# A change to a kernel

A Trainium2 kernel in raw Bass. Each change is traced through the code before it is run; then its result is given, and at the end why.

## The inputs

From the reference program:

~~~python
kernel_name = 'mk_flamingo_gated_d2_seqx_r8_c8e363'
~~~

The reference program's inputs, by name, type and shape:

~~~text
x: float32 [4, 256, 256]
ctx_1024: float32 [4, 256, 128]
g_xattn: float32 [2]
g_ffn: float32 [2]
L0_xattn_Wq: float32 [128, 128]
L0_xattn_bq: float32 [128]
L0_xattn_Wk: float32 [128, 128]
L0_xattn_bk: float32 [128]
L0_ffn_gate_w: float32 [704, 256]
L0_ffn_up_w: float32 [704, 256]
L0_ffn_down_w: float32 [256, 704]
L0_ffn_gate_s: float32 [704]
L0_ffn_up_s: float32 [704]
L0_ffn_down_s: float32 [256]
L1_xattn_in_proj_w: float32 [256, 128]
L1_xattn_conv_w: float32 [256, 4]
L1_xattn_conv_b: float32 [256]
L1_xattn_x_proj_w: float32 [40, 256]
L1_xattn_dt_proj_w: float32 [256, 8]
L1_xattn_dt_proj_b: float32 [256]
L1_xattn_A_log: float32 [256, 16]
L1_xattn_D: float32 [256]
L1_ffn_Wq: float32 [256, 512]
L1_ffn_keys: float32 [4, 128, 2, 64]
L1_ffn_e_down: float32 [2048, 256]
L1_ffn_e_up: float32 [2048, 256]
~~~

## The kernel

This version passes the check below. Parts that the changes do not touch are left out, as marked.

~~~python
import numpy as np
import concourse.bass as bass
from concourse import mybir
from contextlib import ExitStack
P = 128
B, S, D = 4, 256, 256
CTX = 128
T = B * S
NT = T // P
TB = S // P
DK_F = D // P
INTER = 704
NI = (INTER + P - 1) // P
LAST = INTER - (NI - 1) * P
DI, DS, DC, DR = 256, 16, 4, 8
NC = DI // P
XD = DR + 2 * DS
H, K, DK, NK, E = 4, 8, 64, 128, 2048
ROWS = E // NK
HK = H * K
EPS = 1e-5
NPB = DS // B
UNITS = NPB * NC
SLOTS = 4
PAD = S + DC - 1
GROUPS = P // HK
def build(nc, io, out):
    f32, b16, u32, i32 = mybir.dt.float32, mybir.dt.bfloat16, mybir.dt.uint32, mybir.dt.int32
    ALU, ACT, AX = mybir.AluOpType, mybir.ActivationFunctionType, mybir.AxisListType
    ds = bass.ds
    ctx = ExitStack()
    with ctx:
        def sb(name, shape, dt=f32):
            return ctx.enter_context(nc.sbuf_tensor("sb_" + name, shape, dt))
        def sem(name):
            return ctx.enter_context(nc.semaphore(name))
# ... lines 37 to 48 left out
        A = sb("A", [P, NC * DS])
# ... lines 50 to 53 left out
        e_up = sb("e_up", [P, ROWS, D])
        gains = sb("gains", [P, 4])
# ... lines 56 to 65 left out
        xl = sb("xl", [P, TB, D])
# ... lines 67 to 71 left out
        th = sb("th", [P, 2, S])
        ga = sb("ga", [P, 2, S])
        x2T = sb("x2T", [P, DK_F, S])
        hdn = sb("hdn", [P, NI, S])
        ffn = sb("ffn", [P, TB * D])
        u = sb("u", [P, NC, T])
        delta = sb("delta", [P, NC, T])
        du = sb("du", [P, NC, T])
        xdbl = sb("xdbl", [XD, T])
        y = delta
        arena = sb("arena", [P, 18 * T])
        xpad = arena[:, 0:NC * B * PAD].rearrange("p (c b s) -> p c b s", c=NC, b=B)
        conv = arena[:, 3 * T:5 * T].rearrange("p (c b s) -> p c b s", c=NC, b=B)
        sp_v = arena[:, 5 * T:7 * T].rearrange("p (c t) -> p c t", c=NC)
        sp_e = arena[:, 7 * T:9 * T].rearrange("p (c t) -> p c t", c=NC)
        sp_w = arena[:, 9 * T:11 * T].rearrange("p (c t) -> p c t", c=NC)
        sp_l = arena[:, 11 * T:13 * T].rearrange("p (c t) -> p c t", c=NC)
        sp_i = arena[:, 13 * T:15 * T].rearrange("p (c t) -> p c t", c=NC)
        dA = arena[:, 0:4 * T].rearrange("p (s t) -> p s t", s=SLOTS)
        dBu = arena[:, 4 * T:8 * T].rearrange("p (s t) -> p s t", s=SLOTS)
        hs = arena[:, 8 * T:10 * T].rearrange("p (s t) -> p s t", s=2)
        hc = arena[:, 10 * T:14 * T].rearrange("p (s t) -> p s t", s=SLOTS)
        bbc = arena[:, 14 * T:16 * T].rearrange("p (s t) -> p s t", s=2)
        cbc = arena[:, 16 * T:18 * T].rearrange("p (s t) -> p s t", s=2)
        GT = arena[:, 0:4 * T].rearrange("p (r t) -> p r t", r=ROWS)
        Y = arena[:, 4 * T:12 * T].rearrange("p (s j k) -> p s j k", s=TB, k=NK)
        XW = arena[:, 12 * T:16 * T].rearrange("p (s j g r) -> p s j g r", s=TB, g=GROUPS, r=ROWS)
        sims = du[:, :, :].rearrange("p c t -> p (c t)").rearrange("p (s n k) -> p s n k", s=TB, k=NK)
        xnT = arena[:, 16 * T:16 * T + DK_F * S].rearrange("p (k t) -> p k t", k=DK_F)
        qTp = arena[:, 17 * T:18 * T].rearrange("p (h t) -> p h t", h=H)
        spare = u[:, :, :].rearrange("p c t -> p (c t)")
        sz = spare[:, 0:NC * S].rearrange("p (c s) -> p c s", c=NC)
        yz = spare[:, NC * S:2 * NC * S].rearrange("p (c s) -> p c s", c=NC)
        fin = spare[:, T:T + TB * D].rearrange("p (s d) -> p s d", s=TB)
        onehot1 = spare[:, T + TB * D:T + TB * D + HK * ROWS].rearrange("p (j r) -> p j r", r=ROWS)
        NS = 2 * H
        top = sb("top", [P, NS, K])
        topi = sb("topi", [P, NS, K], u32)
        topf = sb("topf", [P, NS, K])
        cand = sb("cand", [P, H, K, K])
        best = sb("best", [P, H, K])
        pk = sb("pk", [P, H, K], u32)
        pab = sb("pab", [P, 2, HK], u32)
        pabf = sb("pabf", [P, 2 * HK])
# ... lines 116 to 118 left out
        V = sb("V", [P, 3, HK])
        VT = sb("VT", [P, TB, 3, HK])
        WG = sb("WG", [P, HK, GROUPS])
        ps = ctx.enter_context(nc.psum_tensor("ps", [P, 8, 512], f32))
        y_ps = ps[:, 0:4, :].rearrange("p (c h) s -> p c (h s)", c=NC)
        front_ps = y_ps
        T_ps = ps[:, 4, :].rearrange("p (k s) -> p k s", k=2)
        mm_ps = ps[:, 5, :].rearrange("p (k s) -> p k s", k=2)
        down_ps_v = ps[:, 6, :].rearrange("p (k s) -> p k s", k=2)
        out_ps = ps[:, 7, :].rearrange("p (k s) -> p k s", k=2)
        W_ps = ps[:, 0:4, :].rearrange("p b (j g r) -> p (b j) g r", g=GROUPS, r=ROWS)
        scratch = nc.dram_tensor("bc_scratch", [2 * DS, T], f32, kind="Internal").ap()
        ld_x, ld_front, ld_small, ld_attn, ld_ffn = (sem("ld_" + n) for n in ("x", "front", "small", "attn", "ffn"))
        ld_keys, ld_exp = sem("ld_keys"), sem("ld_exp")
        consts_ready, iota_ready, pads_ready = sem("consts_ready"), sem("iota_ready"), sem("pads_ready")
        act_step, pool_step = sem("act_step"), sem("pool_step")
        front_step, attn_step, feed_step, keys_step = (sem(n + "_step") for n in ("front", "attn", "feed", "keys"))
        paired, ld_front2, ld_small2 = sem("paired"), sem("ld_front2"), sem("ld_small2")
        ga_scaled, d_ready, top_step = sem("ga_scaled"), sem("d_ready"), sem("top_step")
# ... lines 138 to 148 left out
        da_ready, dbu_ready, scanned, hc_ready, y_added = (sem(n) for n in (
            "da_ready", "dbu_ready", "scanned", "hc_ready", "y_added"))
        xl_ready, xlT_ps, xlT_ready = sem("xl_ready"), sem("xlT_ps"), sem("xlT_ready")
        qk_ps, qk_ready, e_ps, max_ready, exp_ready = (sem(n) for n in (
            "qk_ps", "qk_ready", "e_ps", "max_ready", "exp_ready"))
        att_ready, attT_ps, attT_ready, xm_ps = (sem(n) for n in ("att_ready", "attT_ps", "attT_ready", "xm_ps"))
        xl2_ready, xl2T_ps, xl2T_ready = sem("xl2_ready"), sem("xl2T_ps"), sem("xl2T_ready")
        gu_ps, gate_act, hdn_ready, down_ps, x2_ready = (sem(n) for n in (
            "gu_ps", "gate_act", "hdn_ready", "down_ps", "x2_ready"))
        y_ready, zl_ready, sz_ready, yz_ready, yzT_ps = (sem(n) for n in (
            "y_ready", "zl_ready", "sz_ready", "yz_ready", "yzT_ps"))
        xn_ready, xnT_ps, xnT_ready = sem("xn_ready"), sem("xnT_ps"), sem("xnT_ready")
        q_ps, q_ready, sim_ps, sim_ready, g_ps, g_ready = (sem(n) for n in (
            "q_ps", "q_ready", "sim_ps", "sim_ready", "g_ps", "g_ready"))
        xw_ready, w_ps, gw_ready, up_ps, fin_ready, stored = (sem(n) for n in (
            "xw_ready", "w_ps", "gw_ready", "up_ps", "fin_ready", "stored"))
        block = ctx.enter_context(nc.Block())
        class Steps:
            def __init__(self, per=0):
                self.per, self.base, self.inner = per, 0, 0
            def begin(self, i):
                self.base, self.inner = i * self.per, 0
            def one(self):
                self.inner += 1
                return 1
            def now(self):
                return self.base + self.inner
            def end(self):
                assert self.inner == self.per, (self.inner, self.per)
        def chunk(i):
            return P if i < NI - 1 else LAST
        @block.sync
        def _(sp):
            sp.dma_start(ctxT[:, 0:T // 2], io["ctxT"][:, 0:T // 2]).then_inc(ld_front, 16)
            sp.dma_start(in_w[:, :], io["in_wT"]).then_inc(ld_front, 16)
            sp.dma_start(ctxT[:, T // 2:T], io["ctxT"][:, T // 2:T]).then_inc(ld_front2, 16)
            sp.dma_start(x[:, :].rearrange("p (t d) -> p t d", d=D),
                         io["x"].rearrange("(t p) d -> p t d", p=P)).then_inc(ld_x, 16)
            sp.dma_start(wqT[:, :], io["wqT"]).then_inc(ld_attn, 16)
            sp.dma_start(wkT[:, :], io["wkT"]).then_inc(ld_attn, 16)
            sp.dma_start(bq[:, :], io["bq"]).then_inc(ld_attn, 16)
            sp.dma_start(bk[:, :], io["bk"]).then_inc(ld_attn, 16)
            sp.dma_start(gate_w[:, :, :], io["gate_wT"].rearrange("(k p) n -> p k n", p=P)).then_inc(ld_ffn, 16)
            sp.dma_start(up_w[:, :, :], io["up_wT"].rearrange("(k p) n -> p k n", p=P)).then_inc(ld_ffn, 16)
            full = (NI - 1) * P
            sp.dma_start(down_w[:, 0:NI - 1, :], io["down_wT"][0:full, :].rearrange("(k p) n -> p k n", p=P)).then_inc(ld_ffn, 16)
            sp.dma_start(down_w[0:LAST, NI - 1, :], io["down_wT"][full:INTER, :]).then_inc(ld_ffn, 16)
            sp.wait_ge(xd_ready, T // 512)
            sp.dma_start(scratch, xdbl[DR:XD, :]).then_inc(xd_stored, 16)
            sp.wait_ge(xd_stored, 16)
            def spread(row_b, row_c, slot):
                sp.dma_start(bbc[:, slot, :], scratch[row_b, :].broadcast_to([P, T])).then_inc(b_loaded[slot], 16)
                sp.dma_start(cbc[:, slot, :], scratch[row_c, :].broadcast_to([P, T])).then_inc(c_loaded[slot], 16)
            sp.wait_ge(delta_ready, NC)
            spread(slice(0, 1), slice(DS, DS + 1), 0)
            spread(slice(1, 2), slice(DS + 1, DS + 2), 1)
            with sp.Fori(0, DS // 2 - 1) as m:
                for slot in range(2):
                    sp.wait_ge(dbu_ready, m * (2 * NC) + NC * (slot + 1))
                    sp.wait_ge(hc_ready, m * (2 * NC) + NC * (slot + 1))
                    spread(ds(m * 2 + 2 + slot, 1), ds(m * 2 + 2 + slot + DS, 1), slot)
            sp.sem_inc(stored, 1)
            with sp.Fori(0, B) as b:
                sp.wait_ge(fin_ready, b + 1)
                sp.dma_start(out.rearrange("(t p) d -> p t d", p=P)[:, ds(b * TB, TB), :], fin).then_inc(stored, 16)
            sp.wait_ge(stored, 16 * B + 1)
        @block.gpsimd
        def _(pool):
            pool.memset(xpad[:, :, :, 0:DC - 1], 0.0).then_inc(pads_ready, 1)
            pool.memset(minus_half[:, :], -0.5).then_inc(pool_step, 1)
            pool.memset(ident[:, :], 0.0).then_inc(pool_step, 1)
            pool.wait_ge(pool_step, 2)
            pool.affine_select(out=ident[:, :], in_=ident[:, :], compare_op=ALU.not_equal, fill=1.0,
                               base=0, pattern=[[-1, P]], channel_multiplier=1).then_inc(consts_ready, 1)
            pool.iota(iota_i[:, :], pattern=[[1, P]], base=0, channel_multiplier=0).then_inc(pool_step, 1)
            pool.wait_ge(pool_step, 3)
            pool.tensor_copy(iota_f[:, :], iota_i[:, :]).then_inc(iota_ready, 1)
            pool.memset(group[:, :], 0.0).then_inc(pool_step, 1)
            pool.wait_ge(pool_step, 4)
            for g in range(GROUPS):
                pool.memset(group[g * HK:g * HK + HK, g:g + 1], 1.0).then_inc(iota_ready, 1)
            pool.wait_ge(iota_ready, 1 + GROUPS)
            def power(first, tiles, n):
                pool.wait_ge(veps_ready, n)
                pool.sem_inc(pool_passed, 1)
                pool.tensor_tensor(rstd[:, ds(first, tiles)], veps[:, ds(first, tiles)], minus_half[:, 0:tiles], ALU.pow)\
                    .then_inc(rstd_ready, 1)
            def times_b(b, k):
                state, c = k // NC, k % NC
                pool.wait_ge(b_loaded[state % 2], b * (NPB // 2 * 16) + 16 * (state // 2 + 1))
                pool.wait_ge(scanned, b * UNITS + k + 1)
                pool.tensor_tensor(dBu[:, k % SLOTS, :], du[:, c, :], bbc[:, state % 2, :], ALU.mult)\
                    .then_inc(dbu_ready, 1)
            def add_pair(b, j):
                k = (j // 2) * SLOTS + j % 2
                pool.wait_ge(hc_ready, b * UNITS + k + NC + 1)
                pool.tensor_tensor(hc[:, k % SLOTS, :], hc[:, k % SLOTS, :], hc[:, (k + NC) % SLOTS, :], ALU.add)\
                    .then_inc(paired, 1)
            power(0, NT, 1)
            pool.wait_ge(rstd_ready, 1)
            pool.wait_ge(du_ready, NC)
            pool.dma_start(wqp[:, :, :], io["wqp"].rearrange("(k p) n -> p k n", p=P)).then_inc(ld_keys, 16)
            pool.dma_start(keysT[:, :, :], io["keysT"].rearrange("p (h k) -> p h k", h=H)).then_inc(ld_keys, 16)
            pool.dma_start(e_down[:, :, :], io["e_downT"].rearrange("(k p) n -> p k n", p=P)).then_inc(ld_exp, 16)
            pool.dma_start(e_up[:, :, :], io["e_up"].rearrange("(r p) n -> p r n", p=P)).then_inc(ld_exp, 16)
            power(0, TB, 2)
            def merged(b, more):
                for k in range(5):
                    times_b(b, k)
                add_pair(b, 0)
                times_b(b, 5)
                add_pair(b, 1)
                if more:
                    power((b + 1) * TB, TB, b * 2 + 3)
                times_b(b, 6)
                times_b(b, 7)
                add_pair(b, 2)
                power(b * TB, TB, b * 2 + (4 if more else 3))
                add_pair(b, 3)
            with pool.Fori(0, B - 1) as b:
                merged(b, True)
            merged(B - 1, False)
            with pool.Fori(0, B) as b:
                power(b * TB, TB, b + 2 * B + 2)
        @block.scalar
        def _(act):
            act.dma_start(conv_w[:, :, :], io["conv_w"].rearrange("(c p) n -> p c n", p=P)).then_inc(ld_small, 16)
            act.dma_start(conv_b[:, :], io["conv_b"]).then_inc(ld_small, 16)
            act.dma_start(xp_w[:, :, :], io["xp_wT"].rearrange("(c p) n -> p c n", p=P)).then_inc(ld_small2, 16)
            act.dma_start(dt_w[:, :], io["dt_wT"]).then_inc(ld_small2, 16)
            for dst, name in ((dt_b, "dt_b"), (Dp, "D")):
                act.dma_start(dst[:, :], io[name]).then_inc(ld_small2, 16)
            act.dma_start(A[:, :].rearrange("p (c n) -> p c n", c=NC),
                          io["A_log"].rearrange("(c p) n -> p c n", p=P)).then_inc(ld_small2, 16)
            act.dma_start(gains[:, :], io["gates"].broadcast_to([P, 4])).then_inc(ld_small2, 16)
            act.dma_start(gate_s[:, :], io["gate_s"]).then_inc(ld_small2, 16)
            act.dma_start(up_s[:, :], io["up_s"]).then_inc(ld_small2, 16)
# ... lines 286 to 297 left out
            act.wait_ge(ld_small2, 16 * 9)
            act.activation(gains[:, :], gains[:, :], ACT.Tanh).then_inc(gains_ready, 1)
            act.activation(A[:, :], A[:, :], ACT.Exp).then_inc(act_step, 1)
            for h in range(T // 512):
                act.wait_ge(xd_ps, h + 1)
                act.copy(xdbl[:, h * 512:h * 512 + 512], ps[0:XD, 4 + h, :]).then_inc(xd_ready, 1)
            act.wait_ge(act_step, 1)
            act.mul(A[:, :], A[:, :], -1.0).then_inc(a_ready, 1)
# ... lines 306 to 312 left out
            def copy_xlT(i):
                act.wait_ge(xlT_ps, i + 1)
                act.copy(xlT[:, :, :], T_ps).then_inc(xlT_ready, 1)
            def copy_qk(i):
                act.wait_ge(qk_ps, i + 1)
                act.activation(qT[:, :], mm_ps[:, 0, :], ACT.Identity, bias=bq[:, :]).then_inc(qk_ready, 1)
                act.activation(kT[:, :], mm_ps[:, 1, :], ACT.Identity, bias=bk[:, :]).then_inc(qk_ready, 1)
            def softmax_exp(i):
                act.wait_ge(max_ready, i + 1)
                for m in range(TB):
                    act.activation(att[:, m, :], mm_ps[:, m, :], ACT.Exp, bias=neg_max[:, m:m + 1],
                                   accum_out=row_sum[:, m:m + 1]).then_inc(exp_ready, 1)
            def copy_attT(i):
                act.wait_ge(attT_ps, i + 1)
                act.copy(attT[:, :, :], T_ps).then_inc(attT_ready, 1)
            def copy_x2T(i):
                act.wait_ge(xl2T_ps, i + 1)
                act.copy(x2T[:, :, :], T_ps).then_inc(xl2T_ready, 1)
# ... lines 331 to 344 left out
            def merged(b, more):
                def decay(k):
                    state, c = k // NC, k % NC
                    act.wait_ge(scanned, b * UNITS + k + 1)
                    act.activation(dA[:, k % SLOTS, :], delta[:, c, :], ACT.Exp,
                                   scale=A[:, ds(b * NPB + (c * DS + state), 1)]).then_inc(da_ready, 1)
                def gate(i):
                    m, s = chunk(i), i % 2
                    act.wait_ge(gu_ps, b * NI + i + 1)
                    if i >= 2:
                        act.wait_ge(hdn_ready, b * NI + i - 1)
                    act.activation(th[0:m, s, :], ps[0:m, 6 + s, 0:S], ACT.Tanh, scale=half_gs[0:m, i:i + 1])\
                        .then_inc(gate_act, 1)
                    act.activation(ga[0:m, s, :], ps[0:m, 6 + s, 0:S], ACT.Copy, scale=half_gs[0:m, i:i + 1])\
                        .then_inc(gate_act, 1)
                if more:
                    copy_xlT(b + 1)
                decay(0)
                decay(1)
                gate(0)
                gate(1)
                if more:
                    copy_qk(b + 1)
                decay(2)
                gate(2)
                decay(3)
                if more:
                    softmax_exp(b + 1)
                gate(3)
                decay(4)
                if more:
                    copy_attT(b + 1)
                gate(4)
                decay(5)
                gate(5)
                decay(6)
                decay(7)
                if more:
                    copy_x2T(b + 1)
            with act.Fori(0, B - 1) as b:
                merged(b, True)
            merged(B - 1, False)
            act.wait_ge(y_added, B * UNITS // 2 + 2)
            for c in range(NC):
                act.copy(y[:, c, :], y_ps[:, c, :]).then_inc(y_ready, 1)
            def gate_act_z(i):
                act.wait_ge(zl_ready, i * TB + TB)
                act.activation(sz, xl[:, :, :], ACT.Silu).then_inc(sz_ready, 1)
            def keys_in(i):
                act.wait_ge(xnT_ps, i + 1)
                act.copy(xnT, T_ps).then_inc(xnT_ready, 1)
                for n in range(2):
                    act.wait_ge(q_ps, i * 2 + n + 1)
                    act.copy(qTp[:, 2 * n:2 * n + 2, :], ps[:, 5 + n, :].rearrange("p (h t) -> p h t", h=2)).then_inc(q_ready, 1)
            def copy_sims(i, s):
                for side in range(2):
                    act.wait_ge(sim_ps, i * 2 * TB + 2 * s + side + 1)
                    act.copy(sims[:, s, side * H:side * H + H, :],
                             ps[:, 5 + side, :].rearrange("p (h k) -> p h k", h=H)).then_inc(sim_ready, 1)
            def experts(b, more):
                if more:
                    gate_act_z(b + 1)
                for n in range(ROWS // 2):
                    act.wait_ge(g_ps, b * (ROWS // 2) + n + 1)
                    act.activation(GT[:, 2 * n:2 * n + 2, :], ps[:, 5 + n % 2, :].rearrange("p (r t) -> p r t", r=2),
                                   ACT.Silu).then_inc(g_ready, 1)
                if more:
                    keys_in(b + 1)
                    copy_sims(b + 1, 0)
                    act.wait_ge(xw_ready, b * TB + TB)
                    copy_sims(b + 1, 1)
            gate_act_z(0)
            keys_in(0)
            copy_sims(0, 0)
            copy_sims(0, 1)
            with act.Fori(0, B - 1) as b:
                experts(b, True)
            experts(B - 1, False)
        @block.vector
        def _(dve):
            front = Steps()
            attn = Steps(3 + 2 * TB)
            feed = Steps(2 + 2 * TB)
            keys = Steps(2 + 2 * TB)
            tops = Steps(31)
            def apart():
                dve.sem_inc(dve_passed, 1)
            def tile(i, n=1):
                return x[:, ds(i * D, n * D)]
            def sums(st, st_step, first, n):
                apart()
                for t in range(n):
                    dve.bn_stats(stats[:, t, :], tile(first + t)).then_inc(st_step, st.one())
                dve.wait_ge(st_step, st.now())
                apart()
                for t in range(n):
                    dve.bn_aggr(mv[:, t, :], stats[:, t, :]).then_inc(st_step, st.one())
                dve.wait_ge(st_step, st.now())
                apart()
                dve.tensor_copy(mean[:, ds(first, n)], mv[:, 0:n, 0]).then_inc(st_step, st.one())
                dve.tensor_scalar(veps[:, ds(first, n)], mv[:, 0:n, 1], EPS, None, ALU.add).then_inc(veps_ready, 1)
            def normed(dst, i, n_rstd, signal):
                dve.wait_ge(rstd_ready, n_rstd)
                for t in range(TB):
                    dve.tensor_scalar(dst[:, t, :], tile(i + t), mean[:, ds(i + t, 1)], rstd[:, ds(i + t, 1)],
                                      ALU.subtract, ALU.mult).then_inc(signal, 1)
            dve.wait_ge(ld_x, 16)
            sums(front, front_step, 0, NT)
            dve.wait_ge(ld_small, 32)
            for c in range(NC):
# ... lines 455 to 457 left out
                for k in range(1, DC):
                    dve.wait_ge(front_step, front.now())
                    ins = dve.scalar_tensor_tensor(conv[:, c], xpad[:, c, :, k:k + S], conv_w[:, c, k:k + 1], conv[:, c],
                                                   ALU.mult, ALU.add)
# ... lines 462 to 481 left out
            def row_max(i):
                dve.wait_ge(e_ps, i + 1)
                dve.tensor_reduce(neg_max[:, :], mm_ps, axis=AX.X, op=ALU.max, negate=True).then_inc(max_ready, 1)
            def normalise(i):
                dve.wait_ge(exp_ready, i * TB + TB)
                dve.reciprocal(row_inv[:, :], row_sum[:, :]).then_inc(attn_step, attn.one())
                dve.wait_ge(attn_step, attn.now())
                for m in range(TB):
                    dve.tensor_scalar(att[:, m, :], att[:, m, :], row_inv[:, m:m + 1], None, ALU.mult).then_inc(att_ready, 1)
            def x1(i):
                dve.wait_ge(xm_ps, i + 1)
                dve.scalar_tensor_tensor(tile(i * TB, TB), ps[:, 5, :], gains[:, 0:1], tile(i * TB, TB),
                                         ALU.mult, ALU.add).then_inc(attn_step, attn.one())
                dve.wait_ge(attn_step, attn.now())
                sums(attn, attn_step, i * TB, TB)
# ... lines 497 to 518 left out
            def merged(b, more):
                def scan(k):
                    dve.wait_ge(da_ready, b * UNITS + k + 1)
                    dve.wait_ge(dbu_ready, b * UNITS + k + 1)
                    if k >= 2:
                        dve.wait_ge(hc_ready, b * UNITS + k - 1)
                    for r in range(B):
                        part_t = slice(r * S, r * S + S)
                        last = dve.tensor_tensor_scan(hs[:, k % 2, part_t], dA[:, k % SLOTS, part_t],
                                                      dBu[:, k % SLOTS, part_t], 0.0, ALU.mult, ALU.add)
                    last.then_inc(scanned, 1)
                def times_c(k):
                    state = k // NC
                    dve.wait_ge(c_loaded[state % 2], b * (NPB // 2 * 16) + 16 * (state // 2 + 1))
                    dve.wait_ge(scanned, b * UNITS + SLOTS + k + 1)
                    dve.wait_ge(y_added, b * (UNITS // 2) + (k // SLOTS) * 2 + k % 2 + 1)
                    dve.tensor_tensor(hc[:, k % SLOTS, :], hs[:, k % 2, :], cbc[:, state % 2, :], ALU.mult)\
                       .then_inc(hc_ready, 1)
                def hidden(i):
                    m, s = chunk(i), i % 2
                    dve.wait_ge(gate_act, b * (2 * NI) + 2 * i + 2)
                    dve.scalar_tensor_tensor(ga[0:m, s, :], th[0:m, s, :], 1.0, ga[0:m, s, :], ALU.add, ALU.mult)\
                       .then_inc(ga_scaled, 1)
                    dve.wait_ge(ga_scaled, b * NI + i + 1)
                    dve.scalar_tensor_tensor(hdn[0:m, i, :], ps[0:m, 6 + s, S:2 * S], up_s[0:m, i:i + 1], ga[0:m, s, :],
                                             ALU.mult, ALU.mult).then_inc(hdn_ready, 1)
# ... lines 545 to 580 left out
                dve.tensor_tensor(ffn[:, :].rearrange("p (t d) -> p t d", d=D), down_ps_v,
                                  dsg[:, :].unsqueeze(1).to_broadcast([P, TB, D]), ALU.mult)\
                    .then_inc(feed_step, feed.one())
                dve.wait_ge(feed_step, feed.now())
                dve.tensor_tensor(tile(b * TB, TB), tile(b * TB, TB), ffn[:, :], ALU.add).then_inc(x2_ready, 1)
                dve.wait_ge(x2_ready, b + 1)
                sums(feed, feed_step, b * TB, TB)
                times_c(7)
                dve.wait_ge(hc_ready, b * UNITS + UNITS)
                dve.wait_ge(feed_step, feed.now())
                feed.end()
            with dve.Fori(0, B - 1) as b:
                merged(b, True)
            merged(B - 1, False)
            def gate_in(i):
                normed(xl, i * TB, 2 * B + 1, zl_ready)
                dve.wait_ge(sz_ready, i + 1)
                dve.tensor_tensor(yz, y[:, :, ds(i * S, S)], sz, ALU.mult).then_inc(yz_ready, 1)
            def x3(i):
                keys.begin(i)
                dve.wait_ge(yzT_ps, i + 1)
                dve.scalar_tensor_tensor(tile(i * TB, TB), ps[:, 4, :], gains[:, 1:2], tile(i * TB, TB),
                                         ALU.mult, ALU.add).then_inc(keys_step, keys.one())
                dve.wait_ge(keys_step, keys.now())
                sums(keys, keys_step, i * TB, TB)
                normed(xl, i * TB, i + 2 * B + 2, xn_ready)
                keys.end()
            def top_keys(i, s):
                tops.begin(i * TB + s)
                dve.wait_ge(sim_ready, i * 2 * TB + 2 * s + 2)
                apart()
                for n in range(NS):
                    dve.max(top[:, n, :], sims[:, s, n, :]).then_inc(top_step, tops.one())
                dve.wait_ge(top_step, tops.now())
                apart()
                for n in range(NS):
                    last = dve.max_index(topi[:, n, :], top[:, n, :], sims[:, s, n, :])
                last.then_inc(top_step, tops.one())
                dve.tensor_tensor(cand[:, :, :, :], top[:, 0:H, :].unsqueeze(3).to_broadcast([P, H, K, K]),
                                  top[:, H:NS, :].unsqueeze(2).to_broadcast([P, H, K, K]), ALU.add)\
                    .then_inc(top_step, tops.one())
                dve.wait_ge(top_step, tops.now())
                apart()
                for h in range(H):
                    dve.max(best[:, h, :], cand[:, h, :, :]).then_inc(top_step, tops.one())
                dve.wait_ge(top_step, tops.now())
                apart()
                for h in range(H):
                    dve.max_index(pk[:, h, :], best[:, h, :], cand[:, h, :, :].rearrange("p a b -> p (a b)"))\
                        .then_inc(top_step, tops.one())
                dve.tensor_copy(topf[:, :, :], topi[:, :, :]).then_inc(top_step, tops.one())
                dve.wait_ge(top_step, tops.now())
                pk_v = pk[:, :, :].rearrange("p h k -> p (h k)")
                dve.tensor_single_scalar(pab[:, 0, :], pk_v, 3, ALU.logical_shift_right)
                dve.tensor_single_scalar(pab[:, 1, :], pk_v, K - 1, ALU.bitwise_and).then_inc(top_step, tops.one())
                dve.wait_ge(top_step, tops.now())
                dve.tensor_copy(pabf[:, :], pab[:, :, :].rearrange("p a n -> p (a n)"))\
                    .then_inc(top_step, tops.one())
# ... lines 639 to 653 left out
                dve.tensor_scalar(V[:, 0, :], picked[:, 0:HK], float(ROWS - 1), None, ALU.min)\
                    .then_inc(top_step, tops.one())
                dve.wait_ge(top_step, tops.now())
                dve.tensor_tensor(V[:, 1, :], picked[:, HK:2 * HK], over[:, :], ALU.max)\
                    .then_inc(top_step, tops.one())
                dve.tensor_scalar(V[:, 2, :], best[:, :, :].rearrange("p h k -> p (h k)"), 0.0, None, ALU.max)\
                    .then_inc(top_step, tops.one())
                dve.wait_ge(top_step, tops.now())
                dve.transpose(VT[:, s].rearrange("p q n -> p (q n)"), V[:, :, :].rearrange("p q n -> p (q n)"))\
                    .then_inc(vt_ready, 1)
# ... lines 664 to 670 left out
                dve.tensor_tensor(Y[:, s], iota_f[:, :].unsqueeze(1).to_broadcast([P, HK, NK]),
                                  VT[:, s, 1, :].unsqueeze(2).to_broadcast([P, HK, NK]), ALU.is_equal)\
                    .then_inc(top_step, tops.one())
                dve.wait_ge(top_step, tops.now())
                dve.tensor_tensor(XW[:, s], onehot1.unsqueeze(2).to_broadcast([P, HK, GROUPS, ROWS]),
                                  WG[:, :, :].unsqueeze(3).to_broadcast([P, HK, GROUPS, ROWS]), ALU.mult)\
                    .then_inc(xw_ready, 1)
                tops.end()
            def weigh(b, s):
                dve.wait_ge(g_ready, b * (ROWS // 2) + ROWS // 2)
                dve.wait_ge(w_ps, b * TB + s + 1)
                mine = GT[:, :, s * P:s * P + P].rearrange("p r (g j) -> p r g j", g=GROUPS)
                dve.tensor_tensor(mine, mine, W_ps.rearrange("p j g r -> p r g j"), ALU.mult)\
                   .then_inc(gw_ready, 1)
            def experts(b, more):
                if more:
                    gate_in(b + 1)
                top_keys(b, 1)
                if more:
                    x3(b + 1)
                weigh(b, 0)
                weigh(b, 1)
                if more:
                    top_keys(b + 1, 0)
                dve.wait_ge(up_ps, b * TB + TB)
                dve.wait_ge(stored, b * 16 + 1)
                dve.scalar_tensor_tensor(fin.rearrange("p s d -> p (s d)"), ps[:, 7, :], gains[:, 3:4], tile(b * TB, TB),
                                         ALU.mult, ALU.add).then_inc(fin_ready, 1)
            dve.wait_ge(y_ready, NC)
            dve.wait_ge(iota_ready, 1 + GROUPS)
            gate_in(0)
            x3(0)
            top_keys(0, 0)
            with dve.Fori(0, B - 1) as b:
                experts(b, True)
            experts(B - 1, False)
        @block.tensor
        def _(pe):
            def turn(dst, src, signal):
                for i in range(2):
                    for j in range(2):
                        last = pe.transpose(dst[:, j, i * P:i * P + P], src[:, i, j * P:j * P + P], ident[:, :])
                last.then_inc(signal, 1)
            pe.wait_ge(ld_front, 32)
            for n in range(2 * NC):
# ... lines 716 to 722 left out
            for h in range(T // 512):
                for c in range(NC):
                    last = pe.matmul(ps[0:XD, 4 + h, :], xp_w[:, c, :], u[:, c, h * 512:h * 512 + 512],
                                     start=(c == 0), stop=(c == NC - 1))
                last.then_inc(xd_ps, 1)
            for n in range(2 * NC):
                c, h = n // 2, n % 2
# ... lines 730 to 733 left out
            def project(i):
                pe.matmul(mm_ps[:, 0, :], wqT[:, :], ctxT[:, ds(i * S, S)], start=True, stop=True)
                pe.matmul(mm_ps[:, 1, :], wkT[:, :], ctxT[:, ds(i * S, S)], start=True, stop=True).then_inc(qk_ps, 1)
            def turn_xl(i):
                pe.wait_ge(xl_ready, i * TB + TB)
                turn(T_ps, xl, xlT_ps)
            def energy(i):
                pe.wait_ge(qk_ready, i * 2 + 2)
                for m in range(TB):
                    last = pe.matmul(mm_ps[:, m, :], qT[:, m * P:m * P + P], kT[:, :], start=True, stop=True)
                last.then_inc(e_ps, 1)
            def turn_att(i):
                pe.wait_ge(att_ready, i * TB + TB)
                pe.wait_ge(xlT_ready, i + 1)
                turn(T_ps, att, attT_ps)
            def mix(i):
                pe.wait_ge(attT_ready, i + 1)
                for l in range(TB):
                    for k in range(TB):
                        last = pe.matmul(mm_ps[:, l, :], xlT[:, k, l * P:l * P + P], attT[:, k, :],
                                         start=(k == 0), stop=(k == TB - 1))
                last.then_inc(xm_ps, 1)
            def turn_x2(i):
                pe.wait_ge(xl2_ready, i * TB + TB)
                turn(T_ps, xl, xl2T_ps)
# ... lines 759 to 774 left out
            def merged(b, more):
                def add_y(j):
                    pe.wait_ge(paired, b * (UNITS // 2) + j + 1)
                    c = j % 2
                    for h in range(2):
                        last = pe.matmul(y_ps[:, c, h * 512:h * 512 + 512], ident[:, :], hc[:, c, h * 512:h * 512 + 512],
                                         start=False, stop=False, skip_group_check=True)
                    last.then_inc(y_added, 1)
                def gate_up(i):
                    m, s = chunk(i), i % 2
                    if i >= 2:
                        pe.wait_ge(hdn_ready, b * NI + i - 1)
                    for n, w in enumerate((gate_w, up_w)):
                        for k in range(DK_F):
                            last = pe.matmul(ps[0:m, 6 + s, n * S:n * S + S], w[:, k, i * P:i * P + m], x2T[:, k, :],
                                             start=(k == 0), stop=(k == DK_F - 1))
                    last.then_inc(gu_ps, 1)
                pe.wait_ge(xl2T_ready, b + 1)
                if more:
                    turn_xl(b + 1)
                gate_up(0)
                gate_up(1)
                if more:
                    project(b + 1)
                gate_up(2)
                if more:
                    energy(b + 1)
                gate_up(3)
                add_y(0)
                if more:
                    turn_att(b + 1)
                gate_up(4)
                add_y(1)
                if more:
                    mix(b + 1)
                gate_up(5)
                pe.wait_ge(hdn_ready, b * NI + NI)
                for t in range(TB):
                    for i in range(NI):
                        m = chunk(i)
                        last = pe.matmul(down_ps_v[:, t, :], hdn[0:m, i, t * P:t * P + P], down_w[0:m, i, :],
                                         start=(i == 0), stop=(i == NI - 1))
                last.then_inc(down_ps, 1)
                if more:
                    turn_x2(b + 1)
                add_y(2)
                add_y(3)
            with pe.Fori(0, B - 1) as b:
                merged(b, True)
            merged(B - 1, False)
            def gate_out(i):
                pe.wait_ge(yz_ready, i + 1)
                turn(T_ps, yz, yzT_ps)
            def scores(i, s):
                for side in range(2):
                    if s:
                        pe.wait_ge(sim_ready, i * 2 * TB + side + 1)
                    half = slice(side * DK, side * DK + DK)
                    for h in range(H):
                        last = pe.matmul(ps[:, 5 + side, h * NK:h * NK + NK], qTp[half, h, s * P:s * P + P],
                                         keysT[half, h, :], start=True, stop=True)
                    last.then_inc(sim_ps, 1)
            def queries(i):
                pe.wait_ge(xn_ready, i * TB + TB)
                turn(T_ps, xl, xnT_ps)
                pe.wait_ge(xnT_ready, i + 1)
                for n in range(2):
                    for h in range(2 * n, 2 * n + 2):
                        for k in range(DK_F):
                            last = pe.matmul(ps[:, 5 + n, (h % 2) * S:(h % 2) * S + S], wqp[:, k, h * P:h * P + P], xnT[:, k, :],
                                             start=(k == 0), stop=(k == DK_F - 1))
                    last.then_inc(q_ps, 1)
                pe.wait_ge(q_ready, i * 2 + 2)
            def down(b, n):
                if n < 2:
                    pe.wait_ge(sim_ready, b * 2 * TB + 2 * TB - 1 + n)
                else:
                    pe.wait_ge(g_ready, b * (ROWS // 2) + n - 1)
                for r in range(2):
                    row = 2 * n + r
                    for k in range(DK_F):
                        last = pe.matmul(ps[:, 5 + n % 2, r * S:r * S + S], e_down[:, k, row * NK:row * NK + NK], xnT[:, k, :],
                                         start=(k == 0), stop=(k == DK_F - 1))
                last.then_inc(g_ps, 1)
            def weights(b, s):
                pe.wait_ge(xw_ready, b * TB + s + 1)
                if s:
                    pe.wait_ge(gw_ready, b * TB + s)
                for j in range(HK):
                    last = pe.matmul(W_ps[:, j].rearrange("p g r -> p (g r)"), Y[:, s, j, :],
                                     XW[:, s, j].rearrange("p g r -> p (g r)"), start=True, stop=True)
                last.then_inc(w_ps, 1)
            def up(b, s):
                pe.wait_ge(gw_ready, b * TB + s + 1)
                for r in range(ROWS):
                    last = pe.matmul(out_ps[:, s, :], GT[:, r, s * P:s * P + P], e_up[:, r, :], start=(r == 0), stop=(r == ROWS - 1))
                last.then_inc(up_ps, 1)
            def experts(b, more):
                for n in range(ROWS // 2):
                    down(b, n)
                    if n == 1 and more:
                        gate_out(b + 1)
                weights(b, 0)
                pe.wait_ge(g_ready, b * (ROWS // 2) + ROWS // 2)
                if more:
                    queries(b + 1)
                    scores(b + 1, 0)
                weights(b, 1)
                if more:
                    scores(b + 1, 1)
                up(b, 0)
                up(b, 1)
            pe.wait_ge(ld_keys, 32)
            pe.wait_ge(ld_exp, 32)
            pe.wait_ge(y_ready, NC)
            gate_out(0)
            queries(0)
            scores(0, 0)
            scores(0, 1)
            with pe.Fori(0, B - 1) as b:
                experts(b, True)
            experts(B - 1, False)
def columns(v, n):
    full = np.zeros((n * P,), v.dtype)
    full[:v.size] = v.reshape(-1)
    return np.ascontiguousarray(full.reshape(n, P).T)
def kernel(**inputs):
# ... lines 902 to 925 left out
    io = {k: nc.dram_tensor(k, v.shape, mybir.dt.float32, kind="ExternalInput").ap() for k, v in arrays.items()}
    out = nc.dram_tensor("out", (T, D), mybir.dt.float32, kind="ExternalOutput").ap()
# ... lines 928 to 931 left out
~~~

## The check

Each version is built for the chip and then run in the instruction-level simulator with its race detector on. The run must end, and the outputs must be finite and agree with the reference within bounds. A version can fail by a data race, a semaphore race, a deadlock, NaN or inf, wrong values, a read of memory that it has not written, or a refusal by the build. The simulator fills memory that was never written with NaN and refuses most reads of bytes that still belong to an earlier tile.

## Change 1, to the kernel above

~~~diff
--- before.py
+++ after.py
@@ -23,6 +23,7 @@
 UNITS = NPB * NC
 SLOTS = 4
 PAD = S + DC - 1
+GATE_BANKS = (4, 7, 0, 1)
 GROUPS = P // HK
 def build(nc, io, out):
     f32, b16, u32, i32 = mybir.dt.float32, mybir.dt.bfloat16, mybir.dt.uint32, mybir.dt.int32
@@ -78,7 +79,6 @@
         delta = sb("delta", [P, NC, T])
         du = sb("du", [P, NC, T])
         xdbl = sb("xdbl", [XD, T])
-        y = delta
         arena = sb("arena", [P, 18 * T])
         xpad = arena[:, 0:NC * B * PAD].rearrange("p (c b s) -> p c b s", c=NC, b=B)
         conv = arena[:, 3 * T:5 * T].rearrange("p (c b s) -> p c b s", c=NC, b=B)
@@ -99,11 +99,10 @@
         sims = du[:, :, :].rearrange("p c t -> p (c t)").rearrange("p (s n k) -> p s n k", s=TB, k=NK)
         xnT = arena[:, 16 * T:16 * T + DK_F * S].rearrange("p (k t) -> p k t", k=DK_F)
         qTp = arena[:, 17 * T:18 * T].rearrange("p (h t) -> p h t", h=H)
-        spare = u[:, :, :].rearrange("p c t -> p (c t)")
-        sz = spare[:, 0:NC * S].rearrange("p (c s) -> p c s", c=NC)
-        yz = spare[:, NC * S:2 * NC * S].rearrange("p (c s) -> p c s", c=NC)
-        fin = spare[:, T:T + TB * D].rearrange("p (s d) -> p s d", s=TB)
-        onehot1 = spare[:, T + TB * D:T + TB * D + HK * ROWS].rearrange("p (j r) -> p j r", r=ROWS)
+        gated = u
+        spare = delta[:, :, :].rearrange("p c t -> p (c t)")
+        fin = spare[:, 0:TB * D].rearrange("p (s d) -> p s d", s=TB)
+        onehot1 = spare[:, T:T + HK * ROWS].rearrange("p (j r) -> p j r", r=ROWS)
         NS = 2 * H
         top = sb("top", [P, NS, K])
         topi = sb("topi", [P, NS, K], u32)
@@ -155,8 +154,7 @@
         xl2_ready, xl2T_ps, xl2T_ready = sem("xl2_ready"), sem("xl2T_ps"), sem("xl2T_ready")
         gu_ps, gate_act, hdn_ready, down_ps, x2_ready = (sem(n) for n in (
             "gu_ps", "gate_act", "hdn_ready", "down_ps", "x2_ready"))
-        y_ready, zl_ready, sz_ready, yz_ready, yzT_ps = (sem(n) for n in (
-            "y_ready", "zl_ready", "sz_ready", "yz_ready", "yzT_ps"))
+        zl_ready, sz_ready, yz_ready, yzT_ps = (sem(n) for n in ("zl_ready", "sz_ready", "yz_ready", "yzT_ps"))
         xn_ready, xnT_ps, xnT_ready = sem("xn_ready"), sem("xnT_ps"), sem("xnT_ready")
         q_ps, q_ready, sim_ps, sim_ready, g_ps, g_ready = (sem(n) for n in (
             "q_ps", "q_ready", "sim_ps", "sim_ready", "g_ps", "g_ready"))
@@ -209,9 +207,11 @@
                     spread(ds(m * 2 + 2 + slot, 1), ds(m * 2 + 2 + slot + DS, 1), slot)
             sp.sem_inc(stored, 1)
             with sp.Fori(0, B) as b:
-                sp.wait_ge(fin_ready, b + 1)
-                sp.dma_start(out.rearrange("(t p) d -> p t d", p=P)[:, ds(b * TB, TB), :], fin).then_inc(stored, 16)
-            sp.wait_ge(stored, 16 * B + 1)
+                for s in range(TB):
+                    sp.wait_ge(fin_ready, b * TB + s + 1)
+                    sp.dma_start(out.rearrange("(t p) d -> p t d", p=P)[:, ds(b * TB + s, 1), :],
+                                 fin[:, s:s + 1, :]).then_inc(stored, 16)
+            sp.wait_ge(stored, 16 * NT + 1)
         @block.gpsimd
         def _(pool):
             pool.memset(xpad[:, :, :, 0:DC - 1], 0.0).then_inc(pads_ready, 1)
@@ -268,8 +268,8 @@
             with pool.Fori(0, B - 1) as b:
                 merged(b, True)
             merged(B - 1, False)
-            with pool.Fori(0, B) as b:
-                power(b * TB, TB, b + 2 * B + 2)
+            power(0, TB, 2 * B + 2)
+            power(TB, NT - TB, 2 * B + 3)
         @block.scalar
         def _(act):
             act.dma_start(conv_w[:, :, :], io["conv_w"].rearrange("(c p) n -> p c n", p=P)).then_inc(ld_small, 16)
@@ -384,12 +384,9 @@
             with act.Fori(0, B - 1) as b:
                 merged(b, True)
             merged(B - 1, False)
-            act.wait_ge(y_added, B * UNITS // 2 + 2)
-            for c in range(NC):
-                act.copy(y[:, c, :], y_ps[:, c, :]).then_inc(y_ready, 1)
-            def gate_act_z(i):
-                act.wait_ge(zl_ready, i * TB + TB)
-                act.activation(sz, xl[:, :, :], ACT.Silu).then_inc(sz_ready, 1)
+            for n, batches in enumerate((slice(0, (B - 1) * S), slice((B - 1) * S, B * S))):
+                act.wait_ge(zl_ready, (B - 1 + n) * TB)
+                act.activation(gated[:, :, batches], gated[:, :, batches], ACT.Silu).then_inc(sz_ready, 1)
             def keys_in(i):
                 act.wait_ge(xnT_ps, i + 1)
                 act.copy(xnT, T_ps).then_inc(xnT_ready, 1)
@@ -402,8 +399,6 @@
                     act.copy(sims[:, s, side * H:side * H + H, :],
                              ps[:, 5 + side, :].rearrange("p (h k) -> p h k", h=H)).then_inc(sim_ready, 1)
             def experts(b, more):
-                if more:
-                    gate_act_z(b + 1)
                 for n in range(ROWS // 2):
                     act.wait_ge(g_ps, b * (ROWS // 2) + n + 1)
                     act.activation(GT[:, 2 * n:2 * n + 2, :], ps[:, 5 + n % 2, :].rearrange("p (r t) -> p r t", r=2),
@@ -413,7 +408,6 @@
                     copy_sims(b + 1, 0)
                     act.wait_ge(xw_ready, b * TB + TB)
                     copy_sims(b + 1, 1)
-            gate_act_z(0)
             keys_in(0)
             copy_sims(0, 0)
             copy_sims(0, 1)
@@ -425,7 +419,7 @@
             front = Steps()
             attn = Steps(3 + 2 * TB)
             feed = Steps(2 + 2 * TB)
-            keys = Steps(2 + 2 * TB)
+            keys = Steps()
             tops = Steps(31)
             def apart():
                 dve.sem_inc(dve_passed, 1)
@@ -588,23 +582,32 @@
                 times_c(7)
                 dve.wait_ge(hc_ready, b * UNITS + UNITS)
                 dve.wait_ge(feed_step, feed.now())
+                normed(gated[:, :, ds(b * S, S)], b * TB, b * 2 + (4 if more else 3), zl_ready)
                 feed.end()
             with dve.Fori(0, B - 1) as b:
                 merged(b, True)
             merged(B - 1, False)
-            def gate_in(i):
-                normed(xl, i * TB, 2 * B + 1, zl_ready)
-                dve.wait_ge(sz_ready, i + 1)
-                dve.tensor_tensor(yz, y[:, :, ds(i * S, S)], sz, ALU.mult).then_inc(yz_ready, 1)
+            def times_y(i):
+                dve.wait_ge(sz_ready, 1 if i < B - 1 else 2)
+                mine = gated[:, :, i * S:i * S + S]
+                dve.tensor_tensor(mine, y_ps[:, :, i * S:i * S + S], mine, ALU.mult).then_inc(yz_ready, 1)
             def x3(i):
-                keys.begin(i)
                 dve.wait_ge(yzT_ps, i + 1)
-                dve.scalar_tensor_tensor(tile(i * TB, TB), ps[:, 4, :], gains[:, 1:2], tile(i * TB, TB),
+                dve.scalar_tensor_tensor(tile(i * TB, TB), ps[:, GATE_BANKS[i], :], gains[:, 1:2], tile(i * TB, TB),
                                          ALU.mult, ALU.add).then_inc(keys_step, keys.one())
-                dve.wait_ge(keys_step, keys.now())
-                sums(keys, keys_step, i * TB, TB)
-                normed(xl, i * TB, i + 2 * B + 2, xn_ready)
-                keys.end()
+            dve.wait_ge(y_added, B * UNITS // 2 + 2)
+            for i in range(B):
+                times_y(i)
+            dve.wait_ge(zl_ready, NT)
+            x3(0)
+            dve.wait_ge(keys_step, keys.now())
+            sums(keys, keys_step, 0, TB)
+            for i in range(1, B):
+                x3(i)
+            normed(xl, 0, 2 * B + 2, xn_ready)
+            dve.wait_ge(keys_step, keys.now())
+            sums(keys, keys_step, TB, NT - TB)
+            dve.wait_ge(keys_step, keys.now())
             def top_keys(i, s):
                 tops.begin(i * TB + s)
                 dve.wait_ge(sim_ready, i * 2 * TB + 2 * s + 2)
@@ -682,24 +685,28 @@
                 mine = GT[:, :, s * P:s * P + P].rearrange("p r (g j) -> p r g j", g=GROUPS)
                 dve.tensor_tensor(mine, mine, W_ps.rearrange("p j g r -> p r g j"), ALU.mult)\
                    .then_inc(gw_ready, 1)
+            def finish(b, s):
+                dve.wait_ge(up_ps, b * TB + s + 1)
+                dve.wait_ge(stored, b * (16 * TB) + 1)
+                apart()
+                dve.scalar_tensor_tensor(fin[:, s, :], out_ps[:, s, :], gains[:, 3:4], tile(b * TB + s), ALU.mult, ALU.add)\
+                   .then_inc(fin_ready, 1)
             def experts(b, more):
                 if more:
-                    gate_in(b + 1)
+                    dve.wait_ge(xnT_ps, b + 1)
+                    normed(xl, (b + 1) * TB, 2 * B + 3, xn_ready)
                 top_keys(b, 1)
-                if more:
-                    x3(b + 1)
                 weigh(b, 0)
-                weigh(b, 1)
-                if more:
+                if more:
+                    weigh(b, 1)
                     top_keys(b + 1, 0)
-                dve.wait_ge(up_ps, b * TB + TB)
-                dve.wait_ge(stored, b * 16 + 1)
-                dve.scalar_tensor_tensor(fin.rearrange("p s d -> p (s d)"), ps[:, 7, :], gains[:, 3:4], tile(b * TB, TB),
-                                         ALU.mult, ALU.add).then_inc(fin_ready, 1)
-            dve.wait_ge(y_ready, NC)
+                else:
+                    finish(b, 0)
+                    weigh(b, 1)
+                if more:
+                    finish(b, 0)
+                finish(b, 1)
             dve.wait_ge(iota_ready, 1 + GROUPS)
-            gate_in(0)
-            x3(0)
             top_keys(0, 0)
             with dve.Fori(0, B - 1) as b:
                 experts(b, True)
@@ -823,9 +830,10 @@
                 merged(b, True)
             merged(B - 1, False)
             def gate_out(i):
-                pe.wait_ge(yz_ready, i + 1)
-                turn(T_ps, yz, yzT_ps)
+                pe.wait_ge(yz_ready, i + 1 if i < 2 else B)
+                turn(ps[:, GATE_BANKS[i], :].rearrange("p (k s) -> p k s", k=2), gated[:, :, i * S:i * S + S], yzT_ps)
             def scores(i, s):
+                pe.wait_ge(q_ready, i * 2 + 2)
                 for side in range(2):
                     if s:
                         pe.wait_ge(sim_ready, i * 2 * TB + side + 1)
@@ -834,9 +842,10 @@
                         last = pe.matmul(ps[:, 5 + side, h * NK:h * NK + NK], qTp[half, h, s * P:s * P + P],
                                          keysT[half, h, :], start=True, stop=True)
                     last.then_inc(sim_ps, 1)
-            def queries(i):
+            def turn_xn(i):
                 pe.wait_ge(xn_ready, i * TB + TB)
                 turn(T_ps, xl, xnT_ps)
+            def queries(i):
                 pe.wait_ge(xnT_ready, i + 1)
                 for n in range(2):
                     for h in range(2 * n, 2 * n + 2):
@@ -844,7 +853,6 @@
                             last = pe.matmul(ps[:, 5 + n, (h % 2) * S:(h % 2) * S + S], wqp[:, k, h * P:h * P + P], xnT[:, k, :],
                                              start=(k == 0), stop=(k == DK_F - 1))
                     last.then_inc(q_ps, 1)
-                pe.wait_ge(q_ready, i * 2 + 2)
             def down(b, n):
                 if n < 2:
                     pe.wait_ge(sim_ready, b * 2 * TB + 2 * TB - 1 + n)
@@ -872,22 +880,26 @@
             def experts(b, more):
                 for n in range(ROWS // 2):
                     down(b, n)
-                    if n == 1 and more:
-                        gate_out(b + 1)
+                if more:
+                    turn_xn(b + 1)
                 weights(b, 0)
                 pe.wait_ge(g_ready, b * (ROWS // 2) + ROWS // 2)
                 if more:
                     queries(b + 1)
+                    weights(b, 1)
                     scores(b + 1, 0)
-                weights(b, 1)
-                if more:
+                    up(b, 0)
                     scores(b + 1, 1)
-                up(b, 0)
-                up(b, 1)
+                    up(b, 1)
+                else:
+                    up(b, 0)
+                    weights(b, 1)
+                    up(b, 1)
             pe.wait_ge(ld_keys, 32)
             pe.wait_ge(ld_exp, 32)
-            pe.wait_ge(y_ready, NC)
-            gate_out(0)
+            for i in range(B):
+                gate_out(i)
+            turn_xn(0)
             queries(0)
             scores(0, 0)
             scores(0, 1)
~~~

### Trace

1. Diff, in order.
- `GATE_BANKS = (4, 7, 0, 1)` is added and `y` is removed. `gated = u`, and `spare` moves to `delta` with `fin` at 0:512 and `onehot1` at 1024:1536.
- `y_ready` is removed. SP stores one half batch at a time and ends at `stored` 129.
- Pool's last powers become two, numbered 2B+2 and 2B+3.
- ACT loses the `y_ps` copies and runs two in-place Silus on `gated`.
- DVE adds `normed(gated...)` to merged, static `times_y` and `x3`, the moved `xl` normalisation, and `finish(b, s)`.
- PE uses four gate banks, splits off `turn_xn`, moves the `q_ready` wait into `scores`, and reorders `weights`, `scores` and `up`.
- Parts of kernel, merged and top_keys are left out; nothing is assumed of them.

2. Do `spare` and `gated` fit? HK = 4*8 = 32 and ROWS = 16, so `onehot1` has 512 elements and ends at 1536, inside NC*T = 2048. `fin` ends at 512. `delta` is last read by `decay(7)`, and `scan` waits for that `da_ready`. The first write into `spare` comes in top_keys, later on DVE.

3. Can merged(0) overwrite `u` under the skip matmuls? `times_c(7)` waits for `y_added` at 0 + 1*2 + 1 + 1 = 4. The base of two increments therefore precedes two `add_y` increments. PE matmuls complete in program order, so earlier printed readers of `u` are finished. The new writes sit after `times_c(7)`.

4. Rstd counts. There are 2 powers before merged, then 2b+3 and 2b+4. Batch b's feed statistics give 2b+4, or 9 for b = 3, and the new `normed` uses exactly those. Pool's second power in the batch needs only `add_pair(b, 2)` and the statistics; both come before this wait, so no cycle forms. After merged the count is 2B+1 = 9; the new powers give 10 and 11, which match 2B+2 and 2B+3. The width of 6 is within the earlier width of NT = 8.

5. `zl_ready` is 6 after batches 0 to 2 and 8 after batch 3. The first Silu covers columns 0:768, the second 768:1024. `times_y` waits for `sz_ready` 1, 1, 1, 2. Its operands are one PSUM and one SBUF input with an SBUF output, which the Trainium skill's VectorE rule on PSUM inputs allows. `y_added` reaches 16 + 2 = 18 before the first read.

6. Gate banks. Could a transpose meet a `y_ps` read? `gate_out(0)` and `gate_out(1)` write banks 4 and 7; `gate_out(2)` and `gate_out(3)` write banks 0 and 1 only at `yz_ready` 4, after every `times_y`. Bank 7's last gate readers finish before `hdn_ready` reaches NI, which PE awaited. Bank 4 is rewritten by `turn_xn(0)` only after `xn_ready` 2, and those writes follow every `x3` on DVE. These accesses are closed.

7. Statistics after the gate. `keys_step` is 1 after `x3(0)`, then 3, 5 and 6 through the first sums. Three more `x3` calls make 9, awaited before the second sums. `normed(xl, 0, 10)` gets its mean through the veps increment behind it on DVE, whose queue is FIFO, and then Pool's rstd.

8. Overwriting `xl` in experts(0): DVE waits for `xnT_ps` 1, so the preceding transpose has consumed it. PE waits for `xn_ready` 4 in `turn_xn(1)`. `T_ps` was copied, because `queries(0)` waited for `xnT_ready` 1. PE runs all `down(0, n)` before `turn_xn(1)`, so ACT cannot replace `xnT` underneath them.

9. Reordered scores. `queries(b + 1)` comes after the full `g_ready` wait, freeing banks 5 and 6. `scores` then waits for `q_ready` 2i+2. For s = 1 it waits per bank for `sim_ready` 4i+1 and 4i+2. `sims[:, 1]` is replaced only after `xw_ready` 2b+2. The middle trip b = 1 gives q wait 6, sim waits 9 and 10, xw wait 4.

10. Weights. `weights(b, 1)` waits for `gw_ready` 2b+1, so `W_ps` has been read once. `weights(b+1, 0)` waits for `xw_ready` 2b+3, signalled after `weigh(b, 1)`. GT's next ACT writes depend on `down(b+1, 0)`, issued after `up(b, 1)`. Nothing waits in a ring here, so no deadlock appears.

11. Output slots. `finish(b, s)` waits for `stored` 32b+1. At b = 0 this is 1, at b = 1 it is 33, at b = 3 it is 97. Both stores of the preceding batch are included, and the current store cannot start before `finish(b, 0)`. The final wait is 16*8+1 = 129. The shared count is therefore unambiguous.

12. Bank 7 inside one batch. `out_ps = ps[:, 7, :]` holds both halves. PE in the `more` branch runs `up(b, 0)`, `scores(b + 1, 1)`, `up(b, 1)`. Does `up(b, 1)` wait for `finish(b, 0)`? Its wait is `gw_ready` 2b+2, given by `weigh(b, 1)`. DVE runs `weigh(b, 1)`, `top_keys(b + 1, 0)`, then `finish(b, 0)`. So `up(b, 1)` need not wait for that read.

13. Does `finish(b, 0)` wait for `up(b, 1)`? At b = 0 it waits for `up_ps` 1, which `up(0, 0)` gives; `up(0, 1)` gives 2. The printed wait in `top_keys(1, 0)` is `sim_ready` 6, from `copy_sims(1, 0)`, whose matmuls precede both ups. The printed `scores(1, 1)` waits give PE no link to `finish(0, 0)` either. The removed wait was `up_ps` at `b * TB + TB`, which required both halves. Only `finish(b, 1)` has that value now.

14. Hence DVE may read bank 7 columns 0:256 while PE writes columns 256:512 on all partitions. The Trainium skill's PSUM page says disjoint columns of the same bank and quadrant still collide and that hardware does not arbitrate. The same pair recurs at b = 1 (`up_ps` 3 against 4) and b = 2 (5 against 6).

15. Last trip, b = 3: DVE does `finish(3, 0)` before `weigh(3, 1)`, and `up(3, 1)` waits for `gw_ready` 8. That read is ordered before the second write. The next batch's `up(b+1, 0)` also waits behind DVE's later `weigh`. The gap is confined to the `more` branch.

16. Could timing hide it? `top_keys` holds many DVE instructions, while `up(b, 1)` is sixteen matmuls that can begin soon after `weigh(b, 1)`. Actual overlap is probably rare, but no printed wait supplies an order. If the detector judges only disjoint bytes or observed overlap, the pair may escape; omitted top_keys waits also leave some doubt.

17. The semaphore counts, statistics and aliases close. The one open pair is `finish(b, 0)` against `up(b, 1)` in bank 7 for b = 0 to 2. The forecast is an unordered PSUM bank conflict, with real room for a pass on timing.

Verdict before the run: it fails with a data race (chance of passing: 45 in 100).

### Result

The version failed with a data race.

~~~text
PsumBankConflict: PSUM bank conflict (core 0): DVE READ(ps) and the earlier PE WRITE(ps) both use PSUM bank 7, partitions 0-31, and nothing orders them: the earlier instruction is PE instruction #472 and engine DVE is only synchronized with PE instructions through #448.
Prior Instruction I-2198 :  PE Matmult out=[dt.float32@ps_set+3840:[[4096, 128], [1, 256]]] in=[dt.float32@sb_e_up_set+3840:[[4096, 128], [1, 256]], dt.float32@sb_arena_set+3968:[[18432, 128], [1, 128]]] start_tensor_calc=False stop_tensor_calc=True tile_size=(128, 128) tile_position=(0, 0)  update:S[up_ps]++1
Current Instruction I-1589 : DVE TensorScalarPtr out=[dt.float32@sb_delta_set:[[2048, 128], [1, 256]]] in=[dt.float32@ps_set+3584:[[4096, 128], [1, 256]], dt.float32@sb_gains_set+3:[[4, 128], [1, 1]], dt.float32@sb_x_set:R[DVE_tmp_1594][[2048, 128], [1, 256]]] op0=AluOpType.mult reverse0=False op1=AluOpType.add reverse1=False apply_transpose=False is_tensor_scalar_addr=False is_scalar_tensor_tensor=True is_tensor_tensor_scan=False negate_second_output=False  update:S[fin_ready]++1
~~~

## Trying a fix

Step 13 already found this. DVE's read at ps+3584 is `finish(b, 0)`; PE #472 writes ps+3840 with r = 15 of `up(b, 1)`. Its update of `up_ps` is the increment that the wait for `b * TB + s + 1` leaves out.

~~~diff
--- before.py
+++ after.py
@@ -705,4 +705,5 @@
                     weigh(b, 1)
                 if more:
+                    dve.wait_ge(up_ps, b * TB + TB)
                     finish(b, 0)
                 finish(b, 1)
~~~

Both halves of bank 7 are complete before either is read, at `up_ps` 2, 4 and 6. `up(b, 1)` needs only `weigh(b, 1)` and ACT's score copies, all ahead of this wait, so no cycle arises. The last trip keeps its own order, since `up(3, 1)` awaits `gw_ready` 8. Store counts stay the same. The remaining risk is a second conflict the first one hid, or a left-out wait. Chance of passing: 87 in 100.

The patched version passed the check.

The run confirms that `up_ps` 2b+2 closes the pair; the patched version was not run on a chip. The patch cures the fault but gives up starting `finish(b, 0)` and its store before `up(b, 1)` ends. The forecast's "needs only `weigh(b, 1)` and ACT's score copies" is too narrow: `scores` also awaits `q_ready` 2b+4. A PE wait for `fin_ready` 2b+1 before `up(b, 1)` in the `more` branch is another place; it was not run.

## Why change 1 failed

The deciding rule is on the Trainium skill's PSUM page: two engines that access one bank and quadrant at the same time collide, even at disjoint columns. The earlier kernel was protected by `dve.wait_ge(up_ps, b * TB + TB)` before one read of both halves.

On a chip (not run) an overlap in time would be harmful: the PSUM page gives an error and mostly wrong read data, with no arbitration.

The trace in hindsight. The forecast before the first run was right. Steps 12 to 14 decided it and hold, and step 15 correctly kept the last trip out: the patched version leaves that branch alone and passes.

Step 3's base of two increments on `y_added` rests on left-out lines, though the printed wait for 18 agrees with it. Step 16 guessed that overlap is "probably rare"; no run measures that. Its doubts about "disjoint bytes or observed overlap" and "omitted top_keys waits" are settled: the checker reports bank 7 despite disjoint columns and says nothing orders the pair.

To carry over. When one PSUM read of a whole bank is split into halves with their own, smaller wait counts, check whether the matmuls for the second half, in the same bank, can run during the read of the first in every branch of the loop.
